# A change to a kernel

A Trainium2 kernel in raw Bass for eight cores. Each change is traced through the code before it is run; then its result is given, and at the end why.

## The inputs

From the reference program:

~~~python
kernel_name = 'mk_seq_preln_d1_jaxref_1024_6810e4'
def setup_inputs(seed: int = 0):
    np.random.seed(seed)
    _w = jnp.asarray
    def _L0_attn_setup():
        import jax, jax.numpy as jnp
        import numpy as np
        D_MODEL = 1024
        N_HEAD = 16
        HEAD_DIM = D_MODEL // N_HEAD
        LN_EPS = 1e-05
        def _split_heads(y, B, T):
            return y.reshape(B, T, N_HEAD, HEAD_DIM).transpose(1, 0, 2, 3)
        def _layernorm(y, gamma, beta):
            mu = jnp.mean(y, axis=-1, keepdims=True)
            var = jnp.mean(jnp.square(y - mu), axis=-1, keepdims=True)
            return (y - mu) * jax.lax.rsqrt(var + LN_EPS) * gamma + beta
        key = jax.random.key(seed)
        ks = jax.random.split(key, 8)
        B, T = (2, 2048)
        s = 1.0 / np.sqrt(D_MODEL)
        x = jax.random.normal(ks[0], (B, T, D_MODEL), dtype=jnp.float32)
        Wq = jax.random.uniform(ks[1], (D_MODEL, D_MODEL), jnp.float32, -s, s)
        Wk = jax.random.uniform(ks[2], (D_MODEL, D_MODEL), jnp.float32, -s, s)
        Wv = jax.random.uniform(ks[3], (D_MODEL, D_MODEL), jnp.float32, -s, s)
        Wg = jax.random.uniform(ks[4], (D_MODEL, D_MODEL), jnp.float32, -s, s)
        Wo = jax.random.uniform(ks[5], (D_MODEL, D_MODEL), jnp.float32, -s, s)
        gamma = jnp.ones((D_MODEL,), jnp.float32)
        beta = jnp.zeros((D_MODEL,), jnp.float32)
        return {'x': x, 'Wq': Wq, 'Wk': Wk, 'Wv': Wv, 'Wg': Wg, 'Wo': Wo, 'gamma': gamma, 'beta': beta}
    _L0_attn_in = _L0_attn_setup()
    def _L0_ffn_setup():
        import jax, jax.numpy as jnp
        import numpy as np
        DIM = 1024
        HIDDEN = 3072
        SCALE = 1.0 / 127.0
        def _dequant(w_int, dtype):
            return w_int.astype(dtype) * jnp.asarray(SCALE, dtype)
        key = jax.random.key(seed)
        k_x, k_g, k_u, k_d = jax.random.split(key, 4)
        x = jax.random.normal(k_x, (4, 2048, DIM), dtype=jnp.float32)
        w_gate = jax.random.randint(k_g, (HIDDEN, DIM), -127, 128, dtype=jnp.int32)
        w_up = jax.random.randint(k_u, (HIDDEN, DIM), -127, 128, dtype=jnp.int32)
        w_down = jax.random.randint(k_d, (DIM, HIDDEN), -127, 128, dtype=jnp.int32)
        return {'x': x, 'w_gate': w_gate, 'w_up': w_up, 'w_down': w_down}
    _L0_ffn_in = _L0_ffn_setup()
    _d = {
        "L0_attn_x": _L0_attn_in["x"],
        "L0_attn_Wq": _L0_attn_in["Wq"],
        "L0_attn_Wk": _L0_attn_in["Wk"],
        "L0_attn_Wv": _L0_attn_in["Wv"],
        "L0_attn_Wg": _L0_attn_in["Wg"],
        "L0_attn_Wo": _L0_attn_in["Wo"],
        "L0_attn_gamma": _L0_attn_in["gamma"],
        "L0_attn_beta": _L0_attn_in["beta"],
        "L0_ffn_w_gate": _L0_ffn_in["w_gate"],
        "L0_ffn_w_up": _L0_ffn_in["w_up"],
        "L0_ffn_w_down": _L0_ffn_in["w_down"],
    }
    _x0 = _d["L0_attn_x"]
    _d["L0_attn_x"] = jax.random.normal(jax.random.fold_in(jax.random.key(seed), 1), (1, 16384, 1024), dtype=_x0.dtype)
    del _x0
    return _d
~~~

## The kernel

This version passes the check below. Parts that the changes do not touch are left out, as marked.

~~~python
import numpy as np
import concourse.bass as bass
import concourse.mybir as mybir
from concourse.bass_utils import run_bass_kernel_spmd
F32 = mybir.dt.float32
BF16 = mybir.dt.bfloat16
I32 = mybir.dt.int32
AF = mybir.ActivationFunctionType
ALU = mybir.AluOpType
NCORES = 8
D = 1024
C = 64
TILE = 128
T_OWN = 2048
WU = 256
T_ALL = T_OWN + WU
HID = 3072
NHC = HID // TILE
SCL = 1.0 / 127.0
EPS = 1e-5
NW = 18
NT = [2, 4, 4, 4, 4]
TB = [0, 2, 6, 10, 14]
NG = 5
V_RING = 7
NS = 6
NKT = 2
F_EARLY = 6
def group_of(w):
    return 0 if w < 2 else 1 + (w - 2) // 4
def place(w):
    return w if w < 2 else (w - 2) % 4
def projections(g):
    a, n = TB[g], NT[g]
    out = []
    values = [(a + i, hf) for i in range(n) for hf in range(2)]
    for p in range(8):
        out.append(("G", g, p))
        if p not in (2, 3) or g == NG - 1:
            out += [("V", *v) for v in values[0:1]]
            del values[0:1]
        if p:
            out.append(("L", g, p - 1))
    out += [("L", g, 7), ("ec", g)]
    out += [("K", g, p) for p in range(8)]
    if g:
        out += [("Q", g, p) for p in range(8)]
    out += [("V", *v) for v in values]
    return out
def hidden_order():
    early = [(hc, t4) for h3 in range(0, F_EARLY, 3) for t4 in range(2) for hc in range(h3, h3 + 3)]
    early += [(hc, 2) for hc in range(F_EARLY)]
    late = [(hc, 3) for hc in (*range(2, F_EARLY), 0, 1)]
    rest = [(hc, t4) for hc in range(F_EARLY, NHC) for t4 in range(4)]
    return early, late, rest
def order():
    out = []
    tiles = ("G", "V", "K", "Q", "F", "KT")
    def take(queue, n):
        got = []
        while queue and n:
            got.append(queue.pop(0))
            n -= got[-1][0] in tiles
        while queue and queue[0][0] not in tiles and not n:
            got.append(queue.pop(0))
        return got
    out += [("ln1", 0), ("ln1", 1), ("warm", 30, 7), ("n1", 0), ("T", 0, -2)]
    for w in range(1, NS):
        out += [("warm", 7 if w == 1 else 5, 7), ("n1", w)]
        out += [("ln1", w + 1)] * (w + 1 < NS) + [("T", w, -2)]
    gates = [(g, p) for hf in range(2) for g in range(2) for p in range(4 * hf, 4 * hf + 4)]
    for i, u in enumerate(gates):
        out += [("G", *u)] + [("L", *gates[i - 1])] * (i > 0)
    values = [("V", w, hf) for w in range(NS) for hf in range(2)]
    out += take(values, 1) + [("L", *gates[-1]), ("ec", 0), ("ec", 1)] + take(values, 4)
    out += [("ln1", 6), ("n1", 6)] + take(values, 3) + [("ln1", 7), ("n1", 7)] + values
    out += [("K", 0, p) for p in range(8)] + [("KT", 0, -1), ("KT", 1, -1)]
    for p in range(8):
        out.append(("K", 1, p))
        if p in (0, 2):
            out.append(("T", 6 + p // 2, -2))
        elif p in (3, 5):
            out += [("ln1", 8 + p // 5), ("n1", 8 + p // 5)]
    rest = [("Q", 1, p) for p in range(8)]
    out += [("A", 0), ("vs", 2)] + take(rest, 1) + [("T", 8, -2), ("ln1", 10), ("n1", 10), ("wo",), ("xr", 2), ("xr", 3)] + take(rest, 2)
    out += [("A", 1)] + take(rest, 1) + [("KT", 2, -2)]
    for j in range(4):
        out += take(rest, 1) + [("wm", j)] * (j < 2)
    out += [("T", 9, -2), ("wm", 2), ("wm", 3)]
    early, late, last = hidden_order()
    weights = {12: (0, 1), 13: (2, 3), 14: (4, 5)}
    rows = {12: (0, 1, 2, 3), 13: (4, 5, 6, 7), 14: (8, 9)}
    for g in range(1, NG):
        if g + 1 < NG:
            queue = projections(g + 1)
            if g + 1 == NG - 1:
                queue += [("F", *early[0], "g"), ("F", *early[0], "u")]
            counts = [(3, 2, 1, 0, 2)] * 4
        else:
            queue = [("F", hc, t4, k) for hc, t4 in early[1:] for k in "gu"]
            counts = [(3, 3, 0, 0, 1)] * 4
        for i in range(4):
            w = TB[g] + i
            n = counts[i]
            out.append(("A", w))
            out += [("wgu", hc, w) for hc in weights.get(w, ())]
            out += take(queue, 1)
            if w == 2:
                out += [("wm", 4), ("wm", 5)]
            if w + 1 < NW:
                out.append(("KT", w + 1, w))
            out += take(queue, n[0] - 1)
            out.append(("B", w))
            if w == 2:
                out += [("wm", 6), ("wm", 7)]
            out += [("x2t", r) for r in rows.get(w, ())]
            out += take(queue, 1)
            out += [("Y", w, w), ("ry", w)]
            out += take(queue, 1)
            if w >= 3:
                out.append(("X2", w - 1, w))
            out += take(queue, n[1] - 2)
            if w + 9 < NW:
                out.append(("ln1", w + 9))
            out += take(queue, n[2])
            if w + 9 < NW:
                out.append(("n1", w + 9))
            out.append(("C", w))
            out += take(queue, n[3])
            out.append(("ln2", w))
            out += take(queue, 2 if w == NW - 1 else 1)
            if w + 8 < NW:
                out.append(("T", w + 8, w))
            out += take(queue, n[4] - 1)
            out.append(("n2", w))
            if w + 2 < NW:
                out.append(("xr", w + 2))
        out += queue
    out.append(("X2", NW - 1, NW - 1))
    out += [("F", hc, t4, k) for hc, t4 in late for k in "gu"]
    for i, (hc, t4) in enumerate(last):
        if t4 == 0:
            out.append(("wgu", hc))
        out += [("F", hc, t4, "g"), ("F", hc, t4, "u")]
        if t4 == 2 and hc % 2 == 0 and 3 <= hc // 2 < 11:
            out.append(("wd", hc // 2 - 3))
    out += [("rs", 0), ("rs", 1)]
    for ts in range(16):
        out += [("D", ts, 0), ("D", ts, 1)]
        if ts + 2 < 16:
            out.append(("rs", ts + 2))
    return out
class Own:
    def __init__(self, sem):
        self.n = {}
        self.last = (sem, 0)
    def saw(self, sem, n=None):
        self.n[sem.name] = n or self.n.get(sem.name, 0) + 1
        self.last = (sem, self.n[sem.name])
def build_program():
    nc = bass.Bass("TRN2", target_bir_lowering=False)
    xs = nc.dram_tensor("xs", [T_ALL, D], F32, kind="ExternalInput")
    wqT = nc.dram_tensor("wqT", [D, D], F32, kind="ExternalInput")
    wkT = nc.dram_tensor("wkT", [D, D], F32, kind="ExternalInput")
    wvT = nc.dram_tensor("wvT", [D, D], F32, kind="ExternalInput")
    wgT = nc.dram_tensor("wgT", [2 * TILE, 8 * 512], F32, kind="ExternalInput")
    woT = nc.dram_tensor("woT", [D, D], F32, kind="ExternalInput")
    gamT = nc.dram_tensor("gamT", [TILE, 8], F32, kind="ExternalInput")
    betT = nc.dram_tensor("betT", [TILE, 8], F32, kind="ExternalInput")
    wgi = nc.dram_tensor("wgi", [HID, D], I32, kind="ExternalInput")
    wui = nc.dram_tensor("wui", [HID, D], I32, kind="ExternalInput")
    wdi = nc.dram_tensor("wdi", [HID, D], I32, kind="ExternalInput")
    out = nc.dram_tensor("out", [T_OWN, D], F32, kind="ExternalOutput")
    x2d = nc.dram_tensor("x2d", [T_OWN, D], F32)
    a2d = nc.dram_tensor("a2d", [10 * TILE, D], BF16)
    tri = np.triu(np.ones((C, C), np.float32))
    maskt = nc.inline_tensor(np.tile(tri, (2, 8)), "mask_rep")
    squares = [np.eye(TILE, dtype=np.float32), np.ones((TILE, TILE), np.float32)]
    sqt = nc.inline_tensor(np.concatenate(squares, 1), "squares")
    KB = 1024
    BASE = 16512
    def at(name, cols, dtype, kb):
        return nc.alloc_sbuf_tensor_at(name, [TILE, cols], dtype, offset=int(BASE + kb * KB))
    s_wg = at("s_wg", 8 * D, BF16, 0)
    s_wk = at("s_wk", 8 * D, BF16, 16)
    s_wq = at("s_wq", 8 * D, BF16, 32)
    s_wv = at("s_wv", 8 * D, BF16, 48)
    s_wo = at("s_wo", 8 * D, BF16, 64)
    s_xT = [at(f"s_xT{i}", 4096, BF16, 80 + 8 * i) for i in range(2)]
    s_q = [at(f"s_q{i}", 4096, BF16, 96 + 8 * i) for i in range(2)]
    s_k = [at(f"s_k{i}", 4096, BF16, 112 + 8 * i) for i in range(2)]
    s_V = [at(f"s_V{i}", D, BF16, 128 + 2 * i) for i in range(V_RING)]
    s_VS = [at(f"s_VS{i}", D, BF16, 142 + 2 * i) for i in range(2)]
    s_km = [at(f"s_km{i}", D, BF16, 146 + 2 * i) for i in range(2)]
    s_x = [at(f"s_x{i}", D, F32, 150 + 4 * i) for i in range(2)]
    s_xn = [at(f"s_xn{i}", D, BF16, 158 + 2 * i) for i in range(2)]
    s_e = [at(f"s_e{i}", 512, F32, kb) for i, kb in enumerate((162, 164, 166))]
    s_S = [at(f"s_S{i}", 512, BF16, 168 + i) for i in range(2)]
    s_P = [at(f"s_P{i}", D, BF16, 170 + 2 * i) for i in range(2)]
    s_y = at("s_y", D, BF16, 174)
    s_yT = at("s_yT", D, BF16, 176)
    s_h = [at(f"s_h{i}", 512, BF16, 180 + i) for i in range(3)]
    s_ht = at("s_ht", 512, F32, 183)
    s_xr = [at(f"s_xr{i}", D, F32, 185 + 4 * i) for i in range(2)]
    s_a2 = [at(f"s_a2{i}", D, BF16, 193 + 2 * i) for i in range(2)]
    s_mask = at("s_mask", 512, BF16, 197)
    s_bw = at("s_bw", D, BF16, 198)
    s_ec = [at(f"s_ec{i}", 64, F32, 200 + 0.25 * i) for i in range(2)]
    s_c = at("s_c", 2 * TILE, BF16, 202.25)
    c_id, c_ones = s_c[:, 0:TILE], s_c[:, TILE:2 * TILE]
    s_on = at("s_on", 512, BF16, 178)
    s_eps = at("s_eps", 1, F32, 202)
    s_gam = at("s_gam", 8, F32, 201)
    s_bet = at("s_bet", 8, F32, 201.0625)
    s_st = [at(f"s_st{i}", 32, F32, 201.125 + 0.125 * i) for i in range(6)]
    s_gb = at("s_gb", D, BF16, 170)
    s_gm = at("s_gm", D, F32, 193)
    s_xs = [s_x[0], s_x[1], s_xr[0], s_xr[1], at("s_xs4", D, F32, 170), at("s_xs5", D, F32, 174)]
    s_x2T = [at(f"s_x2T{i}", 4096, BF16, kb) for i, kb in enumerate((0, 8, 48, 56))]
    s_wgu = [at(f"s_wgu{i}", 2048, BF16, kb) for i, kb in enumerate((16, 20, 24, 28, 162, 158))]
    hff_kb = [32, 36, 40, 44, 88, 92]
    hff_kb += [kb for kb in range(64, 144, 4) if kb not in hff_kb]
    s_hff = [at(f"s_hff{i}", 2048, BF16, hff_kb[i]) for i in range(NHC)]
    s_wd = at("s_wd", NHC * D, BF16, 144)
    s_x2 = [at(f"s_x2{i}", D, F32, 192 + 4 * i) for i in range(2)]
    s_act = [at(f"s_act{i}", 512, F32, 203 + 2 * i) for i in range(2)]
    s_aT = [at(f"s_aT{i}", D, BF16, 203 + 2 * i) for i in range(2)]
    p_ring = [nc.alloc_psum_tensor(f"p_r{i}", [TILE, 512], F32) for i in range(4)]
    p_b = [nc.alloc_psum_tensor(f"p_b{i}", [TILE, 512], F32) for i in range(2)]
    p_s = [nc.alloc_psum_tensor(f"p_s{i}", [TILE, 512], F32) for i in range(2)]
    S = nc.alloc_semaphore
    w_in = {n: S(f"w_{n}") for n in ("wg0", "wg1", "wk", "wv", "wq", "wo", "sq", "c")}
    x_in = [S(f"x_in{i}") for i in range(NS)]
    gm_in, bw_in = S("gm_in"), S("bw_in")
    xr_in = [S(f"xr_in{i}") for i in range(2)]
    x2_out = [S(f"x2_out{i}") for i in range(2)]
    a2_out = [S(f"a2_out{i}") for i in range(2)]
    x2t_in = [S(f"x2t_in{i}") for i in range(3)]
    wgu_in = [S(f"wgu_in{i}") for i in range(6)]
    wd_in = S("wd_in")
    rs_in = [S(f"rs_in{i}") for i in range(2)]
    o_out = [S(f"o_out{i}") for i in range(2)]
    pe_g, pe_v, pe_k, pe_q = S("pe_g"), S("pe_v"), S("pe_k"), S("pe_q")
    pe_wo, pe_qk, pe_st, pe_y = S("pe_wo"), S("pe_qk"), S("pe_st"), S("pe_y")
    pe_t, pe_kt, pe_ty, pe_t2 = S("pe_t"), S("pe_kt"), S("pe_ty"), S("pe_t2")
    pe_o, pe_f, pe_d = S("pe_o"), S("pe_f"), S("pe_d")
    a_e, a_S, a_E, a_v, a_y, a_si = S("a_e"), S("a_S"), S("a_E"), S("a_v"), S("a_y"), S("a_si")
    a_r1 = S("a_r1")
    a_xn, a_a2, a_m, a_ry = S("a_xn"), S("a_a2"), S("a_m"), S("a_ry")
    v_m, v_s1, v_k, v_q, v_ec = S("v_m"), S("v_s1"), S("v_k"), S("v_q"), S("v_ec")
    v_bw, v_wo, v_mask, v_add, v_h = S("v_bw"), S("v_wo"), S("v_mask"), S("v_add"), S("v_h")
    v_xn, v_c, v_v = S("v_xn"), S("v_c"), S("v_v")
    tx, tk, ty, t2 = S("tx"), S("tk"), S("ty"), S("t2")
    v_yv, v_gm = S("v_yv"), S("v_gm")
    v_ys, v_o, v_s2, v_hff, v_res = S("v_ys"), S("v_o"), S("v_s2"), S("v_hff"), S("v_res")
    g_vs, g_xb, g_gb = S("g_vs"), S("g_xb"), S("g_gb")
    steps = order()
    RING = {"T": 1, "KT": 1, "Y": 1, "X2": 1, "G": 1, "V": 1, "K": 1, "Q": 1, "F": 1, "D": 1, "C": 2, "wo": 2}
    p_ring = p_ring + p_b + p_s
    bank = {}
    n_ring = 0
    n_banks = 8
    for st in steps:
        if st == ("A", 0):
            n_ring, n_banks = 0, 4
        for i in range(RING.get(st[0], 0)):
            bank[(*st, i)] = n_ring % n_banks
            n_ring += 1
    f_at = {}
    for st in steps:
        if st[0] == "F" and st[3] == "g":
            f_at[st[1:3]] = len(f_at)
    n_of = {}
# ... lines 274 to 278 left out
    def decays(g):
        return 1 + max(n_of[(g, p)] for p in range(8))
    def real(w):
        return w - 2
    def by_scalar(kind, at_w):
        if at_w < 0:
            return at_w == -2
        return kind == "Y" if at_w >= TB[-1] else place(at_w) >= 2
    def values_in(e, w):
        if w < NS:
            e.wait_ge(v_v, 2 * (w + 1))
        else:
            e.wait_ge(a_v, 2 * (w - NS + 1))
    def as_turned(b):
        return p_ring[b][:].bitcast(BF16)
    def xt_of(w):
        g, wl = group_of(w), place(w)
        return s_xT[g % 2][:].rearrange("p (j q c) -> p j q c", j=8, q=4)[:, :, wl, :]
    def rows_free(e, w):
        g = group_of(w)
        if g >= 2:
            e.wait_ge(pe_v, 2 * TB[g - 1])
            e.wait_ge(pe_k, 8 * (g - 1))
            e.wait_ge(pe_q, 8 * (g - 2))
    def x2t_of(r):
        return s_x2T[r // 4][:].rearrange("p (j q c) -> p j q c", j=8, q=4)[:, :, r % 4, :]
    def st_of(w):
        return s_st[w if w < NS else w % 2]
    def wgu_of(hc):
        return (4 + hc, 1) if hc < 2 else ((hc - 2) % 4, (hc - 2) // 4 + 1)
    def rows_of(w):
        if w < NS:
            return s_xs[w], x_in[w], 16
        return s_x[w % 2], x_in[w % 2], 16 * ((w - NS) // 2 + 2)
    def centre(e, j, sem):
        for hf in range(2):
            part = s_wo[:, D * j + 512 * hf:D * j + 512 * (hf + 1)]
            e.scalar_tensor_tensor(part, part, s_gam[:, j:j + 1], s_gm[:, 512 * hf:512 * (hf + 1)],
                                   ALU.mult, ALU.subtract).then_inc(sem, 1)
    def attention_over(e):
        e.wait_ge(pe_o, 32)
        e.wait_ge(a_a2, 16)
        e.wait_ge(x2_out[0], 16 * 8)
        e.wait_ge(x2_out[1], 16 * 8)
        e.wait_ge(t2, 16)
    def tensor_program(t):
        busy = [None] * 8
        def ring(key):
            b = bank[key]
            if busy[b] is not None:
                t.wait_ge(*busy[b])
            return b
        for st in steps:
            kind = st[0]
            if kind == "warm":
                t.wait_ge(v_m, 1)
                for _ in range(st[1]):
                    t.matmul(p_ring[st[2]][:], s_h[0][:, 0:TILE], s_h[0][:], start=True, stop=True)
            elif kind == "T":
                w = st[1]
                if w == 0:
                    t.wait_ge(w_in["sq"], 16)
                t.wait_ge(*((v_xn, w + 1) if w < NS else (a_xn, w - NS + 1)))
                b = ring((*st, 0))
                for q in range(8):
# ... lines 344 to 391 left out
            elif kind == "V":
# ... lines 393 to 401 left out
                mm.then_inc(pe_v, 1)
                busy[b] = (v_v, 2 * w + hf + 1) if w < NS else (a_v, 2 * (w - NS) + hf + 1)
            elif kind in ("K", "Q"):
                g, p = st[1:]
# ... lines 406 to 531 left out
    def vector_program(v):
        own = Own(v_m)
        def moments(src, st, sem):
            for hf in range(2):
                v.bn_stats(st[:, 6 * hf:6 * hf + 6], src[:, 512 * hf:512 * (hf + 1)]).then_inc(v_m, 1)
                own.saw(v_m)
            v.wait_ge(*own.last)
            v.bn_aggr(st[:, 12:14], st[:, 0:12]).then_inc(v_m, 1)
            own.saw(v_m)
            v.wait_ge(*own.last)
            v.tensor_scalar(st[:, 15:16], st[:, 12:13], -1.0, None, ALU.mult).then_inc(sem, 1)
            own.saw(sem)
# ... lines 544 to 552 left out
        for st in steps:
            kind = st[0]
            if kind == "ln1":
                w = st[1]
                x, sem, n = rows_of(w)
                v.wait_ge(sem, n)
                if w >= NS:
                    v.wait_ge(*((v_xn, w - NS + 1) if w < NS + 2 else (a_xn, w - NS - 1)))
                moments(x, st_of(w), v_s1)
            elif kind == "n1" and st[1] < NS:
                w = st[1]
                sm = s_st[w]
                v.wait_ge(a_r1, w + 1)
                if w >= 2:
                    v.wait_ge(pe_t, w - 1)
                v.tensor_scalar(s_xn[w % 2][:], s_xs[w][:], sm[:, 12:13], sm[:, 14:15],
                                ALU.subtract, ALU.mult).then_inc(v_xn, 1)
                own.saw(v_xn)
# ... lines 571 to 601 left out
            elif kind == "L":
# ... lines 603 to 610 left out
                own.saw(v_c)
            elif kind == "V" and st[1] < NS:
                w, hf = st[1:]
                v.wait_ge(pe_v, 2 * w + hf + 1)
# ... lines 615 to 727 left out
                own.saw(v_res)
    def scalar_program(s):
        own = Own(a_m)
        def roots(sm, sem):
            s.activation(sm[:, 16:17], sm[:, 13:14], AF.Ln, bias=s_eps[:]).then_inc(a_m, 1)
            own.saw(a_m)
            s.wait_ge(*own.last)
            s.activation(sm[:, 14:15], sm[:, 16:17], AF.Exp, scale=-0.5).then_inc(sem, 1)
            own.saw(sem)
        def normed(dst, src, sm, free, sem):
            roots(sm, a_m)
            s.wait_ge(*own.last)
            s.activation(sm[:, 17:18], sm[:, 15:16], AF.Copy, scale=sm[:, 14:15]).then_inc(a_m, 1)
            own.saw(a_m)
            s.wait_ge(*own.last)
            if free is not None:
                s.wait_ge(*free)
            s.activation(dst[:], src[:], AF.Identity, scale=sm[:, 14:15], bias=sm[:, 17:18]).then_inc(sem, 1)
            own.saw(sem)
        s.wait_ge(v_m, 2)
        s.activation(s_st[5][:, 16:17], s_eps[:], AF.Ln).then_inc(a_m, 1)
        own.saw(a_m)
        for st in steps:
            kind = st[0]
            if kind == "G":
                n = n_of[st[1:]]
                nt = NT[st[1]] * TILE
                s.wait_ge(pe_g, n + 1)
                if n >= 3:
                    s.wait_ge(a_E, 2 * (n - 2))
                s.activation(s_e[n % 3][:, 0:nt], p_ring[bank[(*st, 0)]][:, 0:nt], AF.Exp, scale=-1.0).then_inc(a_e, 1)
                s.wait_ge(a_e, n + 1)
                if n >= 2:
                    s.wait_ge(v_c, n - 1)
                s.activation(s_S[n % 2][:, 0:nt], s_e[n % 3][:, 0:nt], AF.Ln, bias=1.0).then_inc(a_S, 1)
            elif kind == "ln1" and st[1] < NS:
                w = st[1]
                s.wait_ge(v_s1, w + 1)
                roots(s_st[w], a_r1)
            elif kind == "n1" and st[1] >= NS:
                w = st[1]
                s.wait_ge(v_s1, w + 1)
                normed(s_xn[w % 2], s_x[w % 2], s_st[w % 2], (pe_t, w - 1), a_xn)
            elif kind == "ry":
                r = st[1] - 2
                s.wait_ge(v_yv, r + 1)
                roots(s_st[2 + r % 2], a_ry)
            elif kind == "n2":
                w = st[1]
                r = w - 2
                s.wait_ge(v_s2, r + 1)
                if r < 2:
                    free = (v_wo, 16)
                else:
                    free = (pe_t2, r - 1)
                normed(s_a2[w % 2], s_xr[w % 2], s_st[4 + w % 2], free, a_a2)
            elif kind == "L":
                g, p = st[1:]
                n = n_of[(g, p)]
                nt = NT[g] * TILE
                s.wait_ge(v_c, n + 1)
                if g >= 2 and p == 0:
                    if g > 2:
                        s.wait_ge(pe_y, real(TB[g - 1]))
                    else:
                        s.wait_ge(pe_st, 4)
                cum = s_e[n % 3][:, 0:nt]
                s.activation(s_q[g % 2][:, 512 * p:512 * p + nt], cum, AF.Exp, scale=-1.0).then_inc(a_E, 1)
                s.activation(s_k[g % 2][:].rearrange("p (w q t) -> p w q t", q=8, t=TILE)[:, 0:NT[g], p, :],
                             cum.rearrange("p (w t) -> p w t", t=TILE), AF.Exp, scale=1.0).then_inc(a_E, 1)
            elif kind == "V" and st[1] >= NS:
                w, hf = st[1:]
                s.wait_ge(pe_v, 2 * w + hf + 1)
                if w >= V_RING and hf == 0:
                    s.wait_ge(pe_st, 2 * (w - V_RING + 1))
                    if w - V_RING >= 2:
                        s.wait_ge(pe_y, real(w - V_RING) + 1)
                        s.wait_ge(g_vs, 2 * (real(w - V_RING) + 1))
                s.activation(s_V[w % V_RING][:, 512 * hf:512 * (hf + 1)], p_ring[bank[(*st, 0)]][:],
                             AF.Copy).then_inc(a_v, 1)
            elif kind == "B":
                w = st[1]
                r = w - 2
                if r:
                    s.wait_ge(pe_ty, r)
                s.wait_ge(pe_y, r + 1)
                for hp in range(2):
                    s.activation(s_y[:].rearrange("p (q e o) -> p q e o", q=8, o=C)[:, :, hp, :],
                                 p_b[hp][:].rearrange("p (q o) -> p q o", o=C), AF.Copy).then_inc(a_y, 1)
            elif kind == "T" and by_scalar(*st[::2]):
                w = st[1]
                s.wait_ge(pe_t, w + 1)
                rows_free(s, w)
                s.activation(xt_of(w), as_turned(bank[(*st, 0)]).rearrange("p (j c) -> p j c", j=8),
                                 AF.Copy).then_inc(tx, 1)
            elif kind == "KT" and by_scalar(*st[::2]):
                w = st[1]
                s.wait_ge(pe_kt, w + 1)
                if w >= 2:
                    s.wait_ge(pe_st, 2 * (w - 1))
                s.activation(s_km[w % 2][:], as_turned(bank[(*st, 0)]), AF.Copy).then_inc(tk, 1)
            elif kind == "Y" and by_scalar(*st[::2]):
                r = st[1] - 2
                s.wait_ge(pe_ty, r + 1)
                if r:
                    s.wait_ge(pe_o, 2 * r)
                s.activation(s_yT[:], as_turned(bank[(*st, 0)]), AF.Copy).then_inc(ty, 1)
            elif kind == "X2" and by_scalar(*st[::2]):
                r = st[1] - 2
                s.wait_ge(pe_t2, r + 1)
                if r < 10:
                    if r >= 2:
                        s.wait_ge(a2_out[r % 2], 16 * (r // 2))
                    s.activation(s_aT[r % 2][:], as_turned(bank[(*st, 0)]), AF.Copy).then_inc(t2, 1)
                else:
                    s.wait_ge(pe_v, 2 * NW)
                    s.activation(x2t_of(r), as_turned(bank[(*st, 0)]).rearrange("p (j c) -> p j c", j=8),
                                 AF.Copy).then_inc(t2, 1)
            elif kind == "F" and st[3] == "g":
                hc, t4 = st[1:3]
                i = f_at[(hc, t4)]
                s.wait_ge(pe_f, 2 * i + 1)
                if i == 0:
                    s.wait_ge(a2_out[0], 16 * 5)
                    s.wait_ge(a2_out[1], 16 * 5)
                if i >= 2:
                    s.wait_ge(v_hff, i - 1)
                s.activation(s_act[i % 2][:], p_ring[bank[(*st, 0)]][:], AF.Silu, scale=SCL).then_inc(a_si, 1)
    def sync_program(sy):
        def load_x(w):
            x, sem, n = rows_of(w)
            if w >= NS:
                sy.wait_ge(*((v_xn, w - NS + 1) if w < NS + 2 else (a_xn, w - NS - 1)))
            sy.dma_start(out=x[:], in_=xs.ap()[TILE * w:TILE * (w + 1), :]).then_inc(sem, 16)
        load_x(0)
        load_x(1)
        for st in steps:
            kind = st[0]
            if kind == "n1" and NS - 2 <= st[1] < NS:
                sy.wait_ge(v_xn, st[1] + 1)
                load_x(st[1] + 2)
            elif kind == "n1" and st[1] >= NS:
                w = st[1]
                if w + 2 < NW:
                    load_x(w + 2)
            elif kind == "wo":
                sy.wait_ge(v_gm, 2)
                sy.dma_start(out=s_gm[64:128, :], in_=s_gm[0:64, :]).then_inc(gm_in, 16)
                sy.wait_ge(v_bw, 2)
                sy.dma_start(out=s_bw[0:64, :], in_=s_bw[64:128, :]).then_inc(bw_in, 16)
            elif kind == "xr":
                w = st[1]
                r = w - 2
                if r < 2:
                    sy.wait_ge(v_xn, w + 1)
                else:
                    sy.wait_ge(x2_out[w % 2], 16 * (r // 2))
                    sy.wait_ge(a_a2, r - 1)
                sy.dma_start(out=s_xr[w % 2][:], in_=xs.ap()[TILE * w:TILE * (w + 1), :]).then_inc(xr_in[w % 2], 16)
            elif kind == "ln2":
                w = st[1]
                r = w - 2
                sy.wait_ge(v_o, 2 * (r + 1))
                sy.dma_start(out=x2d.ap()[TILE * r:TILE * (r + 1), :], in_=s_xr[w % 2][:]).then_inc(x2_out[w % 2], 16)
            elif kind == "X2" and st[1] < 12:
                r = st[1] - 2
                sy.wait_ge(t2, r + 1)
                sy.dma_start(out=a2d.ap()[TILE * r:TILE * (r + 1), :], in_=s_aT[r % 2][:]).then_inc(a2_out[r % 2], 16)
            elif kind == "x2t":
                r = st[1]
                if r < 8:
                    sy.wait_ge(pe_g, 8 * NG)
                else:
                    sy.wait_ge(pe_v, 2 * NW)
                sy.wait_ge(a2_out[r % 2], 16 * (r // 2 + 1))
                sy.dma_start(out=x2t_of(r), in_=a2d.ap()[TILE * r:TILE * (r + 1), :].rearrange(
                    "p (j c) -> p j c", j=8)).then_inc(x2t_in[r // 4], 16)
            elif kind == "rs":
                ts = st[1]
                if ts == 0:
                    attention_over(sy)
                if ts >= 2:
                    sy.wait_ge(o_out[ts % 2], 16 * (ts // 2))
                sy.dma_start(out=s_x2[ts % 2][:], in_=x2d.ap()[TILE * ts:TILE * (ts + 1), :]).then_inc(rs_in[ts % 2], 16)
            elif kind == "D" and st[1] == 15:
                ts, hf = st[1:]
                sy.wait_ge(v_res, 2 * ts + hf + 1)
                sy.dma_start(out=out.ap()[TILE * ts:TILE * (ts + 1), 512 * hf:512 * (hf + 1)],
                             in_=s_x2[ts % 2][:, 512 * hf:512 * (hf + 1)]).then_inc(o_out[ts % 2], 16)
            elif kind == "D" and st[2] == 1:
                ts = st[1]
                sy.wait_ge(v_res, 2 * (ts + 1))
                sy.dma_start(out=out.ap()[TILE * ts:TILE * (ts + 1), :], in_=s_x2[ts % 2][:]).then_inc(o_out[ts % 2], 16)
        sy.wait_ge(o_out[0], 16 * 8)
        sy.wait_ge(o_out[1], 16 * 9)
    def gpsimd_program(g_):
        def load_w(s_w, w, sem):
            g_.dma_start(out=s_w[:].rearrange("p (i e) -> p i e", i=8),
                         in_=w.ap().rearrange("(i p) e -> p i e", p=TILE)).then_inc(sem, 16)
        g_.dma_start(out=s_c[:], in_=sqt.ap()).then_inc(w_in["sq"], 16)
        for w in range(2, NS):
            g_.dma_start(out=s_xs[w][:], in_=xs.ap()[TILE * w:TILE * (w + 1), :]).then_inc(x_in[w], 16)
        for hf in range(2):
            g_.dma_start(out=s_wg[:, 4096 * hf:4096 * (hf + 1)],
                         in_=wgT.ap()[TILE * hf:TILE * (hf + 1), :]).then_inc(w_in[f"wg{hf}"], 16)
        g_.dma_start(out=s_mask[:], in_=maskt.ap()).then_inc(w_in["c"], 16)
        g_.dma_start(out=s_gam[:], in_=gamT.ap()).then_inc(w_in["c"], 16)
        g_.dma_start(out=s_bet[:], in_=betT.ap()).then_inc(w_in["c"], 16)
        load_w(s_wv, wvT, w_in["wv"])
        load_w(s_wk, wkT, w_in["wk"])
        load_w(s_wq, wqT, w_in["wq"])
        load_w(s_wo, woT, w_in["wo"])
        own = Own(g_vs)
        def swap_v(w):
            r = w - 2
            values_in(g_, w)
            if r >= 2:
                g_.wait_ge(pe_y, r - 1)
            for par in range(2):
                if own.last[1]:
                    g_.wait_ge(*own.last)
                g_.tensor_copy(s_VS[w % 2][64 * par:64 * (par + 1), :],
                               s_V[w % V_RING][64 * (1 - par):64 * (2 - par), :]).then_inc(g_vs, 1)
                own.saw(g_vs)
        g_.wait_ge(w_in["c"], 16 * 3)
        g_.wait_ge(w_in["sq"], 16)
        g_.wait_ge(v_xn, NS - 1)
        for j in range(8):
            for i, (col, sc) in enumerate(((s_gam, 1.0 / D), (s_bet, 1.0))):
                at_b = TILE * j + 64 * i
                ins = g_.tensor_scalar(s_gb[:, at_b:at_b + 64], c_ones[:, 0:64], col[:, j:j + 1], sc,
                                       ALU.mult, ALU.mult)
        ins.then_inc(g_gb, 1)
        own.saw(g_gb)
        for st in steps:
            kind = st[0]
            if kind == "vs":
                swap_v(st[1])
            elif kind == "A" and 2 <= st[1] < NW - 1:
                swap_v(st[1] + 1)
            elif kind == "xr":
                w = st[1]
                r = w - 2
                g_.wait_ge(xr_in[w % 2], 16 * (r // 2 + 1))
                if r == 0:
                    g_.wait_ge(bw_in, 16)
                if own.last[1]:
                    g_.wait_ge(*own.last)
                g_.tensor_tensor(s_xr[w % 2][:], s_xr[w % 2][:], s_bw[:], ALU.add).then_inc(g_xb, 1)
                own.saw(g_xb)
            elif kind == "wgu":
                hc = st[1]
                slot = wgu_of(hc)[0]
                if hc < F_EARLY:
                    g_.wait_ge(pe_ty, st[2] - 1)
                if hc == 0:
                    g_.wait_ge(pe_g, 8 * NG)
                    g_.wait_ge(a_E, 16 * NG)
                elif hc == 2:
                    g_.wait_ge(pe_k, 8 * NG)
                elif hc >= F_EARLY:
                    g_.wait_ge(pe_f, 2 * (max(f_at[(hc - 4, t4)] for t4 in range(4)) + 1))
                for at_w, w in ((0, wgi), (D, wui)):
                    g_.dma_start(out=s_wgu[slot][:, at_w:at_w + D],
                                 in_=w.ap()[TILE * hc:TILE * (hc + 1), :]).then_inc(wgu_in[slot], 16)
            elif kind == "wd":
                i = st[1]
                if i == 0:
                    attention_over(g_)
                g_.dma_start(
                    out=s_wd[:, 3 * D * i:3 * D * (i + 1)].rearrange("p (hc d) -> p hc d", hc=3),
                    in_=wdi.ap()[3 * TILE * i:3 * TILE * (i + 1), :].rearrange(
                        "(hc p) d -> p hc d", p=TILE)).then_inc(wd_in, 16)
    with nc.Block() as block:
        @block.tensor
        def _(t):
            tensor_program(t)
        @block.vector
        def _(v):
            vector_program(v)
        @block.scalar
        def _(s):
            scalar_program(s)
        @block.sync
        def _(sy):
            sync_program(sy)
        @block.gpsimd
        def _(g_):
            gpsimd_program(g_)
    return nc
def _shard_inputs(inputs):
    x = np.asarray(inputs["L0_attn_x"], np.float32).reshape(16384, D)
    wqT = np.ascontiguousarray(np.asarray(inputs["L0_attn_Wq"], np.float32).T)
    wkT = np.ascontiguousarray(np.asarray(inputs["L0_attn_Wk"], np.float32).T)
    wvT = np.ascontiguousarray(np.asarray(inputs["L0_attn_Wv"], np.float32).T)
    wgT = np.asarray(inputs["L0_attn_Wg"], np.float32).T.reshape(8, TILE, 2, 512)
    wgT = np.ascontiguousarray(wgT.transpose(2, 1, 0, 3)).reshape(2 * TILE, 8 * 512)
    woT = np.ascontiguousarray(np.asarray(inputs["L0_attn_Wo"], np.float32).T)
    gamT = np.ascontiguousarray(
        np.asarray(inputs["L0_attn_gamma"], np.float32).reshape(8, TILE).T)
    betT = np.ascontiguousarray(
        np.asarray(inputs["L0_attn_beta"], np.float32).reshape(8, TILE).T)
    wgi, wui = (
        np.ascontiguousarray(np.asarray(inputs[f"L0_ffn_w_{n}"], np.int32).reshape(NHC, TILE, 8, TILE)
                             .transpose(0, 3, 2, 1)).reshape(HID, D) for n in ("gate", "up"))
    wdi = np.ascontiguousarray(np.asarray(inputs["L0_ffn_w_down"], np.int32).T)
    in_maps = []
    for c in range(NCORES):
        lo = c * T_OWN
        if c == 0:
            xsl = np.concatenate([np.zeros((WU, D), np.float32), x[0:T_OWN]], 0)
        else:
            xsl = np.ascontiguousarray(x[lo - WU:lo + T_OWN])
        in_maps.append(dict(xs=xsl, wqT=wqT, wkT=wkT, wvT=wvT, wgT=wgT, woT=woT,
                            gamT=gamT, betT=betT, wgi=wgi, wui=wui, wdi=wdi))
    return in_maps
def kernel(**inputs):
    in_maps = _shard_inputs(inputs)
    nc = build_program()
    res = run_bass_kernel_spmd(nc, in_maps, core_ids=list(range(NCORES)))
    outs = [np.asarray(res.results[c]["out"]) for c in range(NCORES)]
    full = np.concatenate(outs, axis=0).reshape(1, 16384, D)
    return full.astype(np.float32)
~~~

## The check

Each version is built for the chip and then run in the instruction-level simulator with its race detector on. The run must end, and the outputs must be finite and agree with the reference within bounds. A version can fail by a data race, a semaphore race, a deadlock, NaN or inf, wrong values, a read of memory that it has not written, or a refusal by the build. The simulator fills memory that was never written with NaN and refuses most reads of bytes that still belong to an earlier tile. The race detector takes semaphore waits and drains, with what follows from them, as order. Queue order serves between TensorE's matmuls and transposes, except in the row-tile case below; on another engine it does not order a compute instruction's write after an earlier compute instruction's read, whatever the distance. It also counts as data races, when nothing orders them, two engines on one PSUM bank and 32-partition quadrant, reads included; two matmuls from different row tiles of one tiling mode into one bank and quadrant; and two Pool instructions in which different Q7 cores both read or both write the same 16 partitions, the cores being counted from each operand's start partition. A wait on an engine's compute instruction covers its earlier compute instructions. Most reads of SBUF or PSUM bytes last written under another tensor's name are refused, padding included.

## Change 1, to the kernel above

~~~diff
--- before.py
+++ after.py
@@ -65,12 +65,14 @@
             got.append(queue.pop(0))
         return got
     out += [("ln1", 0), ("ln1", 1), ("warm", 30, 7), ("n1", 0), ("T", 0, -2)]
-    for w in range(1, NS):
-        out += [("warm", 7 if w == 1 else 5, 7), ("n1", w)]
-        out += [("ln1", w + 1)] * (w + 1 < NS) + [("T", w, -2)]
-    gates = [(g, p) for hf in range(2) for g in range(2) for p in range(4 * hf, 4 * hf + 4)]
-    for i, u in enumerate(gates):
-        out += [("G", *u)] + [("L", *gates[i - 1])] * (i > 0)
+    out += [("warm", 7, 7), ("n1", 1), ("T", 1, -2), ("warm", 4, 7)]
+    gates = [(0, p) for p in range(4)]
+    gates += [(1, p) for p in range(4)] + [(0, p) for p in range(4, 8)] + [(1, p) for p in range(4, 8)]
+    out += [("G", 0, 0), ("ln1", 2), ("G", 0, 1), ("n1", 2), ("ln1", 3), ("G", 0, 2), ("G", 0, 3)]
+    out += [("T", 2, -2), ("L", 0, 0), ("n1", 3), ("ln1", 4), ("warm", 5, 7), ("T", 3, -2), ("L", 0, 1)]
+    out += [("n1", 4), ("ln1", 5), ("warm", 5, 7), ("T", 4, -2), ("n1", 5), ("L", 0, 2), ("warm", 5, 7), ("T", 5, -2)]
+    for i in range(4, 16):
+        out += [("G", *gates[i]), ("L", *gates[i - 1])]
     values = [("V", w, hf) for w in range(NS) for hf in range(2)]
     out += take(values, 1) + [("L", *gates[-1]), ("ec", 0), ("ec", 1)] + take(values, 4)
     out += [("ln1", 6), ("n1", 6)] + take(values, 3) + [("ln1", 7), ("n1", 7)] + values
@@ -925,11 +927,11 @@
             g_.dma_start(out=s_w[:].rearrange("p (i e) -> p i e", i=8),
                          in_=w.ap().rearrange("(i p) e -> p i e", p=TILE)).then_inc(sem, 16)
         g_.dma_start(out=s_c[:], in_=sqt.ap()).then_inc(w_in["sq"], 16)
-        for w in range(2, NS):
-            g_.dma_start(out=s_xs[w][:], in_=xs.ap()[TILE * w:TILE * (w + 1), :]).then_inc(x_in[w], 16)
         for hf in range(2):
             g_.dma_start(out=s_wg[:, 4096 * hf:4096 * (hf + 1)],
                          in_=wgT.ap()[TILE * hf:TILE * (hf + 1), :]).then_inc(w_in[f"wg{hf}"], 16)
+            for w in range(2, NS if hf == 0 else 2):
+                g_.dma_start(out=s_xs[w][:], in_=xs.ap()[TILE * w:TILE * (w + 1), :]).then_inc(x_in[w], 16)
         g_.dma_start(out=s_mask[:], in_=maskt.ap()).then_inc(w_in["c"], 16)
         g_.dma_start(out=s_gam[:], in_=gamT.ap()).then_inc(w_in["c"], 16)
         g_.dma_start(out=s_bet[:], in_=betT.ap()).then_inc(w_in["c"], 16)
~~~

### Trace

1. Hunks in order.
 - Hunk 1, `order()`: the loop `for w in range(1, NS)` and the gate loop are replaced by explicit lists. It affects the step order seen by all five engines, the eight-bank ring before `("A", 0)`, and the counters `pe_t`, `tx`, `v_xn`, `a_r1`, `v_s1`, `pe_g`, `a_e`, `a_S`, `v_c`, `a_E`. Buffers are `s_e` (3 slots), `s_S` (2), `s_xn` (2), `s_xs`, `s_xT`, `s_q` and `s_k`.
 - Hunk 2, `gpsimd_program`: the four loads of `s_xs[2..5]` move from before `wg0` to between `wg0` and `wg1`. It touches `x_in[2..5]`, `w_in["wg0"]` and `w_in["wg1"]`.

2. The new list, written out. After the unchanged `("ln1",0) ("ln1",1) warm n1 0 T 0` come: warm 7, n1 1, T 1, warm 4, G(0,0), ln1 2, G(0,1), n1 2, ln1 3, G(0,2), G(0,3), T 2, L(0,0), n1 3, ln1 4, warm, T 3, L(0,1), n1 4, ln1 5, warm, T 4, n1 5, L(0,2), warm, T 5. The loop then runs i=4: G(1,0), L `gates[3]`=(0,3); i=5: G(1,1), L(1,0); i=10: G(0,6), L(0,5); i=15: G(1,7), L(1,6). The unchanged `("L", *gates[-1])` adds L(1,7). Every G and L appears once, every w from 0 to 5 has one ln1, n1 and T, and the later code is unaffected. The set of work is complete, so only the order matters.

3. Numbering. The table `n_of` is filled in left-out lines. Its use as an index into `s_e[n % 3]` and in the wait `s.wait_ge(pe_g, n + 1)` needs it to count the G steps in issue order, since `pe_g` is a completion count. By that reading G(0,0..3) have n = 0, 1, 2, 3. A numbering by group and then p would give these four the same values.

4. Do the norm steps still feed one another? Scalar `ln1` 2 waits `v_s1 >= 3`. Vector reaches `ln1` 2 after n1 1, which waits `a_r1 >= 2`, supplied by scalar `ln1` 1 ahead of it. Vector n1 2 waits `a_r1 >= 3` and `pe_t >= 1`. Scalar's `ln1` 2 stands after G(0,0), which needs PE's first gate product and hence the turned tiles 0 and 1. Those come from T 0 and T 1, copied by the scalar engine because `by_scalar("T", -2)` returns `at_w == -2`. Scalar does T 0 and T 1 before G(0,0), so G(0,0) has its input. This part of the chain moves.

5. Scalar G trips by hand.
 - n=0: waits `pe_g >= 1`, writes `s_e[0]`, `a_e`=1, writes `s_S[0]`, `a_S`=1. No slot waits.
 - n=1: `pe_g >= 2`, writes `s_e[1]` and `s_S[1]`. No slot waits.
 - n=2: `pe_g >= 3`, writes `s_e[2]`. Then `if n >= 2: s.wait_ge(v_c, n - 1)` asks `v_c >= 1`.
 - n=3: `pe_g >= 4`, then `if n >= 3: s.wait_ge(a_E, 2 * (n - 2))` asks `a_E >= 2`.

6. Can `v_c >= 1` arrive while scalar stands in G(0,2)? `v_c` is counted under Vector's `elif kind == "L"` branch (`own.saw(v_c)`), whose body is left out, as is PE's part. In Vector's list L(0,0) follows n1 2 and ln1 3. Vector's n1 2 has `a_r1 >= 3` from scalar `ln1` 2, already passed. For work outside Vector its ln1 3 waits only on `x_in[3]`. PE reaches L(0,0) after G(0,3) and T 2; T 2 needs `v_xn >= 3`, which n1 2 gives, and the banks involved are early slots of an eight-bank ring. The `s_S[0]` input is ready at `a_S` = 1. On the printed lines nothing here depends on a later scalar step, so n=2 is passable and holds only for a time.

7. Can `a_E >= 2` arrive while scalar stands in G(0,3)? The only lines that increment `a_E` are the two activations of scalar's own `elif kind == "L"` branch, each with `.then_inc(a_E, 1)`. The first L in the list is `("L", 0, 0)`, and the added line ends with `("G", 0, 2), ("G", 0, 3)]`, the next line starting `("T", 2, -2), ("L", 0, 0)`. Scalar walks `for st in steps` in order, so its two L(0,0) activations are queued behind the wait at G(0,3). The Trainium skill states that the ScalarE queue is strict FIFO. With `a_E` at 0, the wait for 2 precedes its sole producer on the same queue. Scalar therefore never leaves G(0,3).

8. Was the old order free of this? Formerly the list ran G0, G1, L0, G2, L1, G3, L2: at G3 two Ls were behind it, so `a_E` would be 4 against a need of 2. The three-slot `s_e` ring allows three open gates; the new order opens four before any L. The wait is the ring's reuse guard, as n=3 overwrites `s_e[0]` that L(0,0) still has to read.

9. Does any other path break the wait? `a_E` is not cleared in any printed line, and Pool only reads it (`g_.wait_ge(a_E, 16 * NG)`). An alternative numbering does not help: step 3 gives 3 for G(0,3) either way. The opening activation `s.activation(s_st[5][:, 16:17], ...)` increments `a_m`, not `a_E`.

10. Consequences. Scalar never does T 2 nor `ln1` 4, so `a_r1` stops at 4 (ln1 0 to 3 are done; `ln1` 3 stands before G(0,2)). Vector can do n1 3, then stops at n1 4, which waits `a_r1 >= 5`. PE stops for want of its later inputs, and sync's final `o_out` waits are never met.

11. Hunk 2, briefly. For hf=0 the range is `range(2, NS)`, four loads; for hf=1 it is `range(2, 2)`, none. Each `x_in[w]` still receives 16 once, and Vector waits on it per w. No wait is placed between these DMAs, the destinations are disjoint, and `wg0` and `wg1` have separate semaphores. `s_xs[4]` at 170 KB is later reused as `s_gb`, but Pool waits `v_xn >= 5` first, which covers n1 4's read. This hunk closes.

12. Would a race come earlier? The `s_xn` two-slot reuse keeps `v.wait_ge(pe_t, w - 1)`: n1 3 asks `pe_t >= 2`, with T 1 earlier in the list. The `s_e` and `s_S` reuse guards are intact, and it is such a guard that stalls. Forecast: a certain hang on every schedule, scalar waiting at G(0,3) for `a_E >= 2` that only its own later L(0,0) can supply; no other fault seen precedes it.

Verdict before the run: it deadlocks (chance of passing: 2 in 100).

### Result

The version deadlocked.

~~~text
DeadlockException: Deadlock detected!
simulate(): machine quiescent with 5 timeline(s) still parked — deadlock:
  Core 0: ACT waits for an instruction of its own.
  Core 0: ACT is stuck at I-9092 (EventSemaphore, just before kernel.py:760): a_E (Sem153) is 0 and must be >= 2. ACT I-9100 (Activation, kernel.py:797) would add 1, but comes 8 instructions after this wait, on the same engine; 79 more instructions would add to it.
  Core 0: SP is stuck at I-10308 (EventSemaphore, just before kernel.py:863): v_xn (Sem172) is 4 and must be >= 5. DVE I-7557 (TensorScalarPtr, kernel.py:570) would add 1, but comes 2 instructions after I-7555, where DVE is stuck; 1 more instruction would add to it.
  Core 0: DVE is stuck at I-7555 (EventSemaphore, just before kernel.py:570): a_r1 (Sem157) is 4 and must be >= 5. ACT I-9105 (Activation, kernel.py:737) would add 1, but comes 13 instructions after I-9092, where ACT is stuck; 1 more instruction would add to it.
  Core 0: PL is stuck at I-10555 (EventSemaphore, just before kernel.py:960): v_xn (Sem172) is 4 and must be >= 5. DVE I-7557 (TensorScalarPtr, kernel.py:570) would add 1, but comes 2 instructions after I-7555, where DVE is stuck; 1 more instruction would add to it.
  Core 0: PE is stuck at I-279 (EventSemaphore, just before kernel.py:346): v_xn (Sem172) is 4 and must be >= 5. DVE I-7557 (TensorScalarPtr, kernel.py:570) would add 1, but comes 2 instructions after I-7555, where DVE is stuck; 1 more instruction would add to it.
~~~

## Trying a fix

Step 7 of the trace found the stall: ACT at G(0,3) needs `a_E` >= 2 while L(0,0) stands behind it. A repair puts L(0,0) first. The slip reaches further: the new ring gives T 3 bank 7, and the `warm` before T 4 and T 5 still write bank 7.

~~~diff
--- before.py
+++ after.py
@@ -69,7 +69,7 @@
     gates = [(0, p) for p in range(4)]
     gates += [(1, p) for p in range(4)] + [(0, p) for p in range(4, 8)] + [(1, p) for p in range(4, 8)]
-    out += [("G", 0, 0), ("ln1", 2), ("G", 0, 1), ("n1", 2), ("ln1", 3), ("G", 0, 2), ("G", 0, 3)]
-    out += [("T", 2, -2), ("L", 0, 0), ("n1", 3), ("ln1", 4), ("warm", 5, 7), ("T", 3, -2), ("L", 0, 1)]
-    out += [("n1", 4), ("ln1", 5), ("warm", 5, 7), ("T", 4, -2), ("n1", 5), ("L", 0, 2), ("warm", 5, 7), ("T", 5, -2)]
+    out += [("G", 0, 0), ("ln1", 2), ("G", 0, 1), ("n1", 2), ("ln1", 3), ("G", 0, 2)]
+    out += [("T", 2, -2), ("L", 0, 0), ("G", 0, 3), ("n1", 3), ("ln1", 4), ("warm", 5, 7), ("T", 3, -2), ("L", 0, 1)]
+    out += [("n1", 4), ("ln1", 5), ("warm", 5, 0), ("T", 4, -2), ("n1", 5), ("L", 0, 2), ("warm", 5, 1), ("T", 5, -2)]
     for i in range(4, 16):
         out += [("G", *gates[i]), ("L", *gates[i - 1])]
~~~

L(0,0) now supplies `a_E` = 2 before G(0,3), whose `v_c` >= 2 comes from L(0,1) on engines that need nothing later from ACT. Banks run T 2 on 5, G(0,3) on 6, T 3 on 7, T 4 on 0, T 5 on 1. The moved warm products write banks 0 and 1, whose tiles ACT copied before G(0,0) could run. The remaining risk is a left-out wait in the G or L branches; it looks small. Chance of passing: 87 in 100.

The patched version passed the check.

The run confirms that the patched version passes; it was not run on a chip. The patch cures the stall and leaves the guard in place. It gives up having G(0,3) ahead of T 2 and L(0,0). Placing G(0,3) after L(0,1) would also meet the wait. Moving the `warm` steps to banks 0 and 1 was not tested alone, and its safety rests on a likely wait of PE's left-out G branch for ACT's copies.

## Why change 1 failed

The deciding rule is in the code, the wait for `a_E` and its sole producers, together with the strict FIFO that the Trainium skill's page on PSUM gives for ScalarE. Before the change, the alternation of G and L let the reuse guard of the three-slot `s_e` ring be met: two L steps stood before the fourth gate. A chip would hang too (not run), because the queue cannot pass its own wait.

The reordering brings a second hazard, by the code alone; no run reported it. A PE write to a bank must be ordered after the other engine's read of what the bank held. In tensor_program a "warm" step waits only for `v_m` and does not call `ring`, so nothing printed orders it after ACT's copy of T 3. Before the change T 0 to T 5 took banks 0 to 5, and bank 7 was first given out to G(0,1), after the last "warm" step.

The trace in hindsight. The forecast was right, by the true cause, and step 7 decided it. Step 5's counts, step 8's old order and step 10's `a_r1` of 4 hold.

Step 3 rested on the left-out numbering `n_of`; the message's required value of 2 agrees with n=3. Step 6 rested on left-out vector and PE lines; ACT standing at the `a_E` wait shows that, in this run, `v_c` did reach 1 and G(0,2) was passed. The trace did not follow the fixed bank of the `warm` steps through the new ring order; the deadlock came before that could show. The patched version keeps the second hunk, the moved loads, so the check raised nothing against it there.

To carry over. When a step list shared by in-order engines is reordered, take each ring-reuse semaphore that an engine both raises and waits for, and count how many of its producers precede each wait on that engine: with three `s_e` slots, the fourth gate needs one L step before it. Then recount the ring's banks against every step that names a bank by a fixed number.
